# Two-layer transformer with local, cross and retention attention, MLP and mixture-of-experts

A Trainium2 kernel in raw Bass, and a series of changes to it. Each change is traced through the code, then its result is given.

The kernel keeps 16 tiles of 128 tokens by 256 features in SBUF and passes them through five attention layers and three feed-forward layers. `pipeline` skews the stages of a tile over steps: in step s an engine works on tiles s - 1 to s + 3, first written out, then in a hardware loop of two steps per trip. PE does transposes, projections and value sums into PSUM banks, ScalarE and VectorE move them out and do softmax and norms, GpSimd computes inverse roots, masks and residual bases, and SP issues the loads and stores. Each engine has its own instruction stream, and all order between engines comes from named semaphores. Most of their thresholds are computed by `reached`, `n_reached` and `units` from the number of increments per tile and layer.

## The inputs

The reference program's inputs, by name, type and shape:

~~~text
x: float32 [16, 128, 256]
ctx_1024: float32 [16, 128, 256]
mask_BxS2_bf0: bool [16, 128]
L0_attn_ln1_g: float32 [256]
L0_attn_ln1_b: float32 [256]
L0_attn_w_qkv: float32 [256, 768]
L0_attn_b_qkv: float32 [768]
L0_attn_w_out: float32 [256, 256]
L0_attn_b_out: float32 [256]
L0_attn_ln2_g: float32 [256]
L0_attn_ln2_b: float32 [256]
L0_attn_w1: float32 [256, 1024]
L0_attn_b1: float32 [1024]
L0_attn_w2: float32 [1024, 256]
L0_attn_b2: float32 [256]
L0_xattn_Wq: float32 [256, 256]
L0_xattn_bq: float32 [256]
L0_xattn_Wk: float32 [256, 256]
L0_xattn_bk: float32 [256]
L0_xattn_Wv: float32 [256, 256]
L0_xattn_bv: float32 [256]
L0_xattn_Wo: float32 [256, 256]
L0_xattn_bo: float32 [256]
L0_ffn_norm1_w: float32 [256]
L0_ffn_norm2_w: float32 [256]
L0_ffn_wq: float32 [256, 256]
L0_ffn_wk: float32 [256, 256]
L0_ffn_wv: float32 [256, 256]
L0_ffn_wo: float32 [256, 256]
L0_ffn_router_w: float32 [256, 8]
L0_ffn_sh_gate: float32 [256, 512]
L0_ffn_sh_up: float32 [256, 512]
L0_ffn_sh_down: float32 [512, 256]
L0_ffn_e_gate: float32 [8, 256, 512]
L0_ffn_e_up: float32 [8, 256, 512]
L0_ffn_e_down: float32 [8, 512, 256]
L1_attn_WQ: float32 [16, 16, 256]
L1_attn_WK: float32 [16, 16, 256]
L1_attn_WV: float32 [16, 16, 256]
L1_attn_WO: float32 [256, 256]
L1_attn_gamma: float32 [256]
L1_attn_beta: float32 [256]
L1_xattn_Wq: float32 [256, 256]
L1_xattn_bq: float32 [256]
L1_xattn_Wk: float32 [256, 256]
L1_xattn_bk: float32 [256]
L1_xattn_Wv: float32 [256, 256]
L1_xattn_bv: float32 [256]
L1_xattn_Wo: float32 [256, 256]
L1_xattn_bo: float32 [256]
L1_ffn_gate_w: float32 [16, 256]
L1_ffn_gate_b: float32 [16]
L1_ffn_We1: float32 [16, 256, 128]
L1_ffn_be1: float32 [16, 128]
L1_ffn_We2: float32 [16, 128, 256]
L1_ffn_be2: float32 [16, 256]
L1_ffn_We3: float32 [16, 256, 128]
L1_ffn_be3: float32 [16, 128]
L1_ffn_ws1: float32 [256, 256]
L1_ffn_bs1: float32 [256]
L1_ffn_ws2: float32 [256, 256]
L1_ffn_bs2: float32 [256]
L1_ffn_ws3: float32 [256, 256]
L1_ffn_bs3: float32 [256]
~~~

## The kernel

This version passes the check below. Parts that the changes do not touch are left out, as marked.

~~~python
import numpy as np
import concourse.bass as bass
from concourse import mybir
from contextlib import ExitStack
P = 128
D = 256
KC = D // P
NT = 16
H = 16
HD = D // H
HB = 4
NG = H // HB
VW = HD + 1
BIG = 1e30
FAR = 3e38
W_QKV, W_O = 0, KC * 3 * D
W_COLS = W_O + KC * D
ATT0, XATT0, ATT1, RET, XATT1 = range(5)
CROSS = (XATT0, XATT1)
ROTARY = (XATT0, RET)
TWO_NORMS = (ATT0, ATT1)
BRANCH = (ATT0, ATT1)
OUT_BIAS = (ATT0, XATT0, XATT1)
MLP, MOE0, MOE1 = range(3)
F_EXPERTS = {MLP: 2, MOE0: 9, MOE1: 18}
F_CHUNKS = {MLP: 4, MOE0: 4, MOE1: 1}
F_ROUTED = {MLP: 0, MOE0: 8, MOE1: 16}
GROUPS, GT = 4, 4
GN = GT * P
VEC = ["ln1_g", "ln1_b", "bq0", "bk0", "ln2_g", "ln2_b", "xbq", "xbk", "n1_w", "n2_w", "gamma",
       "beta", "ybq", "ybk"]
ROW = ["bv0", "bo0", "b2", "xbv", "xbo", "ybv", "ybo"]
C_ID, C_CAUSAL, C_BAND, C_HEAD, C_IOTA, C_CLAMP, C_ZKEYS = 0, 128, 256, 384, 388, 404, 405
C_ROT = 406
C_DECAY = C_ROT + 2 * 2 * 4 * P
C_COLS = C_DECAY + H * P
# ... lines 37 to 39 left out
def constants():
    c = np.zeros((P, C_COLS), np.float32)
    i = np.arange(P)
    c[:, C_ID:C_ID + P] = np.eye(P)
    c[:, C_CAUSAL:C_CAUSAL + P] = np.where(i[None] <= i[:, None], 0.0, -BIG)
    c[:, C_BAND:C_BAND + P] = np.where((i[None] <= i[:, None]) & (i[:, None] - i[None] <= 64), 0.0, -BIG)
    for j in range(HB):
        c[:, C_HEAD + j] = (i // HD) % HB == j
    c[:, C_IOTA:C_IOTA + 16] = np.arange(16)
    c[:, C_CLAMP] = np.where(i < 64, 0.0, FAR)
    c[:, C_ZKEYS] = np.where(i < 64, 64.0, 0.0)
    half = HD // 2
    pos = np.arange(P, dtype=np.float32)
    pair = (i % HD) // 2
    sign = np.where(i % 2 == 0, -1.0, 1.0).astype(np.float32)
    vec = (np.arange(0, HD, 2, dtype=np.float32) + np.float32(0.4 * HD)) / np.float32(1.4 * HD)
    power = (np.arange(-(P // 2), P - P // 2, dtype=np.float32)) / np.float32(128)
    scale = (vec[None] ** power[:, None]).astype(np.float32)
    inv = (1.0 / np.float32(10000.0) ** (np.arange(half, dtype=np.float32) / np.float32(half))).astype(np.float32)
    ang = pos[:, None] * inv[None]
    rot = c[:, C_ROT:C_DECAY].reshape(P, 2, 2, 4, P)
    for m, sc in ((0, scale), (1, scale), (2, 1 / scale), (3, 1 / scale)):
        rot[:, 0, 0, m] = (np.cos(ang) * sc).T[pair]
        rot[:, 0, 1, m] = (np.sin(ang) * sc).T[pair] * sign[:, None]
    angle = (np.float32(10.0) ** (np.float32(-4.0) * (np.arange(0, HD, 2, dtype=np.float32) / HD))).astype(np.float32)
    ang = pos[:, None] * angle[None]
    rot[:, 1, 0, :] = np.cos(ang).T[pair][:, None]
    rot[:, 1, 1, :] = (np.sin(ang).T[pair] * sign[:, None])[:, None]
    g = (1.0 - 2.0 ** (-5.0 - np.arange(H))).astype(np.float32)
    diff = i[None, :] - i[:, None]
    dec = np.exp(np.maximum(diff, 0)[:, None, :].astype(np.float32) * np.log(g)[None, :, None])
    c[:, C_DECAY:] = (dec * (diff >= 0)[:, None, :]).reshape(P, H * P)
    return c
class Tile:
    def __init__(self, l, t, p):
        self.l, self.t, self.p = l, t, p
    def back(self, d):
        if isinstance(self.t, int) and self.t < d:
            return Tile(self.l - 1, self.t - d + NT, (self.p + d) % 2) if self.l else None
        return Tile(self.l, self.t - d, (self.p + d) % 2)
SOME = {"var2": TWO_NORMS, "rstd2": TWO_NORMS, "v_norm": TWO_NORMS, "base_sb": (ATT0, XATT0, ATT1, XATT1),
        "swapped": ROTARY, "zmax_sb": (ATT0,), "zero_exp": (ATT0,), "pad_mask": (XATT0,), "pad_in": (XATT0,), "gn_var": (RET,),
        "gn_eps": (RET,), "gn_rstd": (RET,)}
PER_TILE = {"scores_out": (NG,) * 5, "p_sub": (NG, NG, NG, 0, NG), "probs": (NG, NG, NG, 0, NG),
            "pT_out": (NG, NG, NG, 0, NG), "pT_sb": (NG, NG, NG, 0, NG), "ret_sb": (0, 0, 0, NG, 0),
            "dve_ln": (2, 1, 1, 1, 1), "dve_sm": (2 * NG, NG, NG, 0, NG),
            "dve_o": (2, 1, 1, 4, 1), "pool_r": (2, 1, 2, 1, 1), "pool_m": (0, 3, 0, 3, 0)}
def increments(name, l):
    if name in PER_TILE:
        return PER_TILE[name][l]
    return int(l in SOME.get(name, range(5)))
def reached(name, tile, k=None):
    per = increments(name, tile.l)
    base = sum(increments(name, l) * NT for l in range(tile.l))
    return tile.t * per + (base + (per if k is None else k))
def build(nc, A):
    f32, bf16, u32, u8 = mybir.dt.float32, mybir.dt.bfloat16, mybir.dt.uint32, mybir.dt.uint8
    ALU, ACT, AX = mybir.AluOpType, mybir.ActivationFunctionType, mybir.AxisListType
    ctx = ExitStack()
    with ctx:
        def sb(name, shape, dt=f32):
            return ctx.enter_context(nc.sbuf_tensor(name, shape, dt))
# ... lines 102 to 155 left out
        ps = ctx.enter_context(nc.psum_tensor("ps", [P, 8, 512], f32))
        B_O, B_T, B_QK, B_VY = 4, 5, 6, 7
        ident = const[:, C_ID:C_ID + P]
        head_mask = const[:, C_HEAD:C_HEAD + HB]
        iota = const[:, C_IOTA:C_IOTA + 16]
        def vec(name, c):
            return vecs[:, VEC.index(name), c:c + 1]
        def row(name):
            return rows[:, ROW.index(name), :]
        S = {}
        def sem(name):
            if name not in S:
                S[name] = ctx.enter_context(nc.semaphore(name))
            return S[name]
        for name in ("var1 rstd1 u_norm var2 rstd2 v_norm base_sb uT_out hT_sb qk_out v_out qk_sb swapped km_sb va_sb "
                     "scores_out p_sub probs pT_out pT_sb ret_sb pv_out zero_exp o_norm oT_out oT_sb y_out x_done "
                     "ctx_in0 ctx_in1 pad_mask pad_in gn_var gn_rstd zmax_sb gn_eps dve_ln dve_sm dve_o pool_r pool_m "
                     "n_sq n_var n_rstd n_norm n_base n_out n_sb fT_sb lg_out lg_sb dve_n pool_n "
                     "x_in0 x_in1 x_in2 x_in3 const_in late_in w_att0 w_att1 w_att2 w_att3 w_att4 w_ffn0 w_ffn1 setup passed gate gate_p gate_done comb_out comb_sb bias_out bias_done "
                     "gate_out up_out act_done hid_done down_out acc_done comb_e_sb act_gate stored").split():
            sem(name)
        def wait(eng, name, tile, k=None):
            if tile is not None:
                eng.wait_ge(S[name], reached(name, tile, k))
        def wait_apart(eng, *waits):
            for name, n in waits:
                eng.wait_ge(S[name], n)
            eng.sem_inc(S["passed"], 1)
        def n_reached(name, f, t, k=None):
            per = {"dve_n": 1}.get(name, 1)
            layers = {"n_base": (MLP, MOE0), "lg_out": (MOE0, MOE1), "lg_sb": (MOE0, MOE1)}.get(name, (MLP, MOE0, MOE1))
            return t * per + NT * per * sum(1 for g in layers if g < f) + (per if k is None else k)
        def pipeline(eng, layers, step):
            first, end = NT * layers[0], NT * (layers[-1] + 1)
            def written_out(a, b):
                for s in range(a, b):
                    step({d: Tile((s + d) // NT, (s + d) % NT, (s + d) % 2) for d in range(-1, 4) if first <= s + d < end})
            for l in layers:
                written_out(NT * l - 3 if l == layers[0] else NT * l, NT * l + 3)
                with eng.Fori(0, 5) as i:
                    for j in range(2):
                        step({d: Tile(l, i * 2 + (3 + j + d), (3 + j + d) % 2) for d in range(-1, 4)})
                written_out(NT * l + 13, NT * (l + 1))
            written_out(end, end + 1)
        def norm_pipeline(eng, step):
            for s in range(-1, 3):
                step({d: (s + d, (s + d) % 2) for d in (-1, 0, 1) if 0 <= s + d < NT})
            with eng.Fori(0, 6) as i:
                for j in range(2):
                    step({d: (i * 2 + (3 + j + d), (3 + j + d) % 2) for d in (-1, 0, 1)})
            for s in range(15, 17):
                step({d: (s + d, (s + d) % 2) for d in (-1, 0, 1) if 0 <= s + d < NT})
        def experts(eng, f, body):
            n = F_EXPERTS[f]
            body(0, 0)
            pairs_ = (n - 1) // 2
            if pairs_ > 1:
                with eng.Fori(0, pairs_) as i:
                    for j in range(2):
                        body(i * 2 + (1 + j), (1 + j) % 2)
            else:
                pairs_ = 0
            for e in range(1 + 2 * pairs_, n):
                body(e, e % 2)
        def before(f):
            return sum(F_EXPERTS[g] for g in range(f))
        def buffer(f, p):
            return (before(f) + p) % 2
        def weights_in(eng, f, e, p):
            b = buffer(f, p)
            if isinstance(e, int):
                eng.wait_ge(S["w_ffn%d" % b], 16 * ((before(f) + e - b) // 2 + 1))
            else:
                eng.wait_ge(S["w_ffn%d" % b], (e - p) * 8 + 16 * ((before(f) + p - b) // 2 + 1))
        def units(name, f, e, g, k):
            def per(fl):
# ... lines 232 to 242 left out
        LAST = {MLP: ATT0, MOE0: ATT1, MOE1: XATT1}
        block = ctx.enter_context(nc.Block())
        @block.sync
        def _(sp):
            xv = A["x"].rearrange("s t d -> t s d")
            sp.dma_start(x_all[:, 0:GT, :], xv[:, 0:GT, :]).then_inc(S["x_in0"], 16)
            sp.dma_start(const[:, 0:C_ROT], A["const"][:, 0:C_ROT]).then_inc(S["const_in"], 16)
            sp.dma_start(vecs[:], A["vecs"].rearrange("p (v c) -> p v c", c=KC)).then_inc(S["const_in"], 16)
            sp.dma_start(rows[:], A["rows"].rearrange("a (r d) -> a r d", d=D).to_broadcast([P, len(ROW), D])).then_inc(S["const_in"], 16)
            sp.dma_start(w_att[:, ATT0, :], A["w_att"][ATT0]).then_inc(S["w_att0"], 16)
            for g in range(1, GROUPS):
                sp.dma_start(x_all[:, g * GT:(g + 1) * GT, :], xv[:, g * GT:(g + 1) * GT, :]).then_inc(S["x_in%d" % g], 16)
            sp.dma_start(const[:, C_ROT:C_COLS], A["const"][:, C_ROT:C_COLS]).then_inc(S["late_in"], 16)
            sp.dma_start(router[:], A["router"].rearrange("p (c e) -> p c e", c=KC)).then_inc(S["late_in"], 16)
            sp.dma_start(gate_b[:], A["gate_b"].to_broadcast([P, 16])).then_inc(S["late_in"], 16)
            sp.dma_start(be2[:], A["be2"]).then_inc(S["late_in"], 16)
            sp.dma_start(pad_u8[:], A["pad"].rearrange("(a s) k -> a s k", a=1).to_broadcast([P, NT, P])).then_inc(S["late_in"], 16)
            for l in range(1, 5):
                sp.dma_start(w_att[:, l, :], A["w_att"][l]).then_inc(S["w_att%d" % l], 16)
            def load_experts(f):
                def load(e, p):
                    if not isinstance(e, int) or before(f) + e >= 2:
                        if isinstance(e, int) and e < 2:
                            q = f - 1
                            sp.wait_ge(S["down_out"], units("down_out", q, F_EXPERTS[q] - 2 + e, GROUPS - 1, GT))
                        else:
                            sp.wait_ge(S["down_out"], units("down_out", f, e - 2, GROUPS - 1, GT))
                    src = A["w_f%d" % f]
                    src = src[e] if isinstance(e, int) else src[bass.ds(e, 1)].rearrange("a p n -> (a p) n")
                    sp.dma_start(w_ffn[:, buffer(f, p), 0:f_cols(f)], src).then_inc(S["w_ffn%d" % buffer(f, p)], 16)
                return load
            def load_ctx(layers):
                def step(at):
                    if 2 in at and at[2].l in CROSS:
                        wait(sp, "v_out", at[2].back(2))
                        src = A["ctxT"][at[2].t] if isinstance(at[2].t, int) else \
                            A["ctxT"][bass.ds(at[2].t, 1)].rearrange("a p n -> (a p) n")
                        sp.dma_start(ctxT[:, at[2].p].rearrange("p c k -> p (c k)"), src).then_inc(S["ctx_in%d" % at[2].p], 16)
                pipeline(sp, layers, step)
            experts(sp, MLP, load_experts(MLP))
            load_ctx((XATT0, ATT1))
            experts(sp, MOE0, load_experts(MOE0))
            load_ctx((RET, XATT1))
            experts(sp, MOE1, load_experts(MOE1))
            out = A["out"].rearrange("s t d -> t s d")
            for g in range(GROUPS):
                sp.wait_ge(S["acc_done"], units("acc_done", MOE1, F_EXPERTS[MOE1] - 1, g, GT))
                sp.dma_start(out[:, g * GT:(g + 1) * GT, :], x_all[:, g * GT:(g + 1) * GT, :]).then_inc(S["stored"], 16)
            sp.wait_ge(S["stored"], 16 * GROUPS)
        @block.gpsimd
        def _(pool):
            pool.wait_ge(S["const_in"], 48)
            for ins in (nc.gpsimd.memset(half_neg[:], -0.5), nc.gpsimd.memset(va[:], 1.0), nc.gpsimd.memset(grp[:], -FAR),
                        nc.gpsimd.memset(comb[:], 1.0), nc.gpsimd.tensor_copy(id_bf[:], ident),
                        nc.gpsimd.tensor_copy(mask_bf[:, 0], const[:, C_CAUSAL:C_CAUSAL + P]),
                        nc.gpsimd.tensor_copy(mask_bf[:, 1], const[:, C_BAND:C_BAND + P])):
                ins.then_inc(S["setup"], 1)
            pool.wait_ge(S["setup"], 7)
            def inverse_root(tile, which, p):
                var_, eps = ("var1", 1e-5) if which == 0 else ("var2", 1e-6 if tile.l == ATT1 else 1e-5)
                wait_apart(pool, (var_, reached(var_, tile)))
                nc.gpsimd.tensor_scalar(eps_sum[:, p], mv[:, p, 1:2], eps, None, ALU.add).then_inc(S["pool_r"], 1)
                wait(pool, "pool_r", tile, which + 1)
                nc.gpsimd.tensor_tensor(rstd[:, p, which:which + 1], eps_sum[:, p], half_neg[:, 0:1],
                                        ALU.pow).then_inc(S["rstd1" if which == 0 else "rstd2"], 1)
            def keys(tile):
                p = tile.p
                if tile.l in ROTARY:
                    r = const[:, C_ROT:C_DECAY].rearrange("p (l s m k) -> p l s m k", l=2, s=2, m=2 * KC)[:, ROTARY.index(tile.l)]
                    wait(pool, "qk_sb", tile)
                    nc.gpsimd.tensor_tensor(qk_cos[:], qk[:, p], r[:, 0], ALU.mult).then_inc(S["pool_m"], 1)
                    wait(pool, "swapped", tile)
                    nc.gpsimd.tensor_tensor(qk_swap[:], qk_swap[:], r[:, 1], ALU.mult).then_inc(S["pool_m"], 1)
                    wait(pool, "pool_m", tile, 2)
                    nc.gpsimd.tensor_tensor(qk[:, p], qk_cos[:], qk_swap[:], ALU.add).then_inc(S["pool_m"], 1)
                    wait_apart(pool, ("pool_m", reached("pool_m", tile, 3)))
                two = tile.back(2)
                wait_apart(pool, *[(n, reached(n, q)) for n, q in (("qk_sb", tile), ("scores_out", two)) if q is not None])
# ... lines 321 to 324 left out
                if tile.l == XATT0:
                    nc.gpsimd.tensor_copy(pad_bf[:, p:p + 1], pad_u8[:, at_tile(tile.t), :]).then_inc(S["pad_in"], 1)
                    wait_apart(pool, ("pad_in", reached("pad_in", tile)))
                    nc.gpsimd.tensor_scalar(pad_bf[:, p], pad_bf[:, p], -BIG, None, ALU.mult).then_inc(S["pad_mask"], 1)
            def base(tile):
                if tile.l == RET:
# ... lines 331 to 335 left out
                if tile.l == ATT1:
                    nc.gpsimd.tensor_copy(dst[:, t], src).then_inc(S["base_sb"], 1)
                else:
                    b = {ATT0: "bo0", XATT0: "xbo", XATT1: "ybo"}[tile.l]
                    nc.gpsimd.tensor_tensor(dst[:, t], src, row(b).unsqueeze(1), ALU.add).then_inc(S["base_sb"], 1)
            def step(at):
                if -1 in at and at[-1].l == RET:
                    tile = at[-1]
                    wait_apart(pool, ("gn_var", reached("gn_var", tile)))
                    nc.gpsimd.tensor_scalar(gn[:, tile.p, 1], gn[:, tile.p, 0], 1.0 / HD, 1e-5, ALU.mult,
                                            ALU.add).then_inc(S["gn_eps"], 1)
                    wait(pool, "gn_eps", tile)
                    nc.gpsimd.tensor_tensor(gn[:, tile.p, 2], gn[:, tile.p, 1], half_neg[:], ALU.pow).then_inc(S["gn_rstd"], 1)
                if 3 in at:
                    inverse_root(at[3], 0, at[3].p)
                    base(at[3])
                    if at[3].l in TWO_NORMS:
                        inverse_root(at[3], 1, at[3].p)
                if 1 in at:
                    keys(at[1])
            def norm_stage(f):
                def step(at):
                    if 1 in at:
                        t, p = at[1]
                        wait_apart(pool, ("n_var", n_reached("n_var", f, t)))
                        per, eps = (1.0 / D, 1e-6) if f == MOE0 else (1.0, 1e-5)
                        nc.gpsimd.tensor_scalar(eps_sum[:, p], mv[:, p, 1:2], per, eps, ALU.mult,
                                                ALU.add).then_inc(S["pool_n"], 1)
                        pool.wait_ge(S["pool_n"], n_reached("pool_n", f, t))
                        nc.gpsimd.tensor_tensor(rstd[:, p, 0:1], eps_sum[:, p], half_neg[:, 0:1], ALU.pow).then_inc(S["n_rstd"], 1)
                    if 0 in at:
                        t, p = at[0]
                        tt = at_tile(t)
                        wait_apart(pool, ("n_sb", n_reached("n_sb", f, t)))
                        nc.gpsimd.tensor_copy(fT[:, :, columns(t)], hT[:, p]).then_inc(S["fT_sb"], 1)
                        if f == MLP:
                            nc.gpsimd.tensor_tensor(x_all[:, tt], x_all[:, tt], r_all[:, tt], ALU.add).then_inc(S["gate_p"], 1)
                            wait_apart(pool, ("gate_p", t + 1))
                            nc.gpsimd.tensor_tensor(x_all[:, tt], x_all[:, tt], row("b2").unsqueeze(1), ALU.add).then_inc(S["n_base"], 1)
                        if f == MOE0:
                            nc.gpsimd.tensor_tensor(x_all[:, tt], x_all[:, tt], r_all[:, tt], ALU.add).then_inc(S["n_base"], 1)
# ... lines 377 to 388 left out
        def _(pe):
            mm, tr = nc.tensor.matmul, nc.tensor.transpose
            def scores(tile):
# ... lines 392 to 394 left out
                if tile.l == XATT0:
                    wait(pe, "pad_mask", tile)
                stationary = KC if tile.l == RET else 0
                for g in range(NG):
# ... lines 399 to 406 left out
            def turn_in(tile):
                wait(pe, "v_norm" if tile.l in TWO_NORMS else "u_norm", tile)
                wait(pe, "hT_sb", tile.back(1))
                wait(pe, "oT_sb", tile.back(4))
                src = v if tile.l in TWO_NORMS else u
                for c in range(KC):
                    last = tr(ps[:, B_T, c * P:(c + 1) * P], src[:, tile.p, c * P:(c + 1) * P], ident)
                last.then_inc(S["uT_out"], 1)
            def turn_out(tile, at):
                wait(pe, "o_norm", tile)
                if 2 not in at:
                    wait(pe, "hT_sb", last_of(tile))
                    wait(pe, "oT_sb", tile.back(1))
                for c in range(KC):
                    last = tr(ps[:, B_T, D + c * P:D + (c + 1) * P], o[:, tile.p, c * P:(c + 1) * P], ident)
                last.then_inc(S["oT_out"], 1)
            def last_of(tile):
                return tiles_of({ATT0: ATT0, XATT0: ATT1, ATT1: ATT1}.get(tile.l, XATT1), NT - 1)
            def project(tile):
                p = tile.p
                w = w_att[:, tile.l, W_QKV:W_O].rearrange("p (c n) -> p c n", c=KC)
                if isinstance(tile.t, int) and tile.t == 0:
                    pe.wait_ge(S["w_att%d" % tile.l], 16)
                wait(pe, "hT_sb", tile)
                if tile.l in CROSS:
                    pe.wait_ge(S["ctx_in%d" % p], (tile.t - p) * 8 + 16 + 16 * (NT // 2) * CROSS.index(tile.l))
                wait(pe, "qk_sb", tile.back(1))
                kv = ctxT if tile.l in CROSS else hT
                for m in range(2 * KC):
                    for c in range(KC):
                        src = hT if m < KC else kv
                        last = mm(ps[:, B_QK, m * P:(m + 1) * P], w[:, c, m * P:(m + 1) * P], src[:, p, c, :],
                                  start=(c == 0), stop=(c == KC - 1))
                last.then_inc(S["qk_out"], 1)
                wait(pe, "va_sb", tile.back(1))
                wait(pe, "x_done", tile.back(3))
                for c in range(KC):
                    last = mm(ps[:, B_VY, 0:D], kv[:, p, c, :], w[:, c, 2 * D:3 * D], start=(c == 0), stop=(c == KC - 1))
                last.then_inc(S["v_out"], 1)
            def out_project(tile, at):
                w = w_att[:, tile.l, W_O:W_COLS].rearrange("p (c n) -> p c n", c=KC)
                wait(pe, "oT_sb", tile)
                if 1 not in at:
                    wait(pe, "va_sb", last_of(tile))
                    wait(pe, "x_done", tile.back(1))
                for c in range(KC):
                    last = mm(ps[:, B_VY, D:2 * D], oT[:, tile.p, c, :], w[:, c, :], start=(c == 0), stop=(c == KC - 1))
                last.then_inc(S["y_out"], 1)
            def weigh_values(tile):
                p = tile.p
                def values(g):
                    wait(pe, "ret_sb" if tile.l == RET else "pT_sb", tile, g + 1)
                    for j in range(HB):
                        h = g * HB + j
                        last = mm(ps[:, B_O, h * VW:(h + 1) * VW], probsT[:, g, j, :], va[:, p, h, :], start=True, stop=True)
                    if g == NG - 1:
                        last.then_inc(S["pv_out"], 1)
                for g in range(NG):
# ... lines 465 to 469 left out
                    if g == 0:
                        wait(pe, "va_sb", tile)
                        wait(pe, "o_norm", tile.back(1))
                    if g:
                        values(g - 1)
                values(NG - 1)
            def step(at):
                if 0 in at:
                    scores(at[0])
                if 2 in at:
                    turn_in(at[2])
                if -1 in at:
                    turn_out(at[-1], at)
                if 1 in at:
                    project(at[1])
                if -1 in at:
                    out_project(at[-1], at)
                if 0 in at:
                    weigh_values(at[0])
            def norm_stage(f):
                def step(at):
                    if 0 in at:
                        t, p = at[0]
                        pe.wait_ge(S["n_norm"], n_reached("n_norm", f, t))
                        if not (isinstance(t, int) and t == 0):
                            pe.wait_ge(S["n_sb"], n_reached("n_sb", f, t - 1))
                        for c in range(KC):
                            last = tr(ps[:, B_T, c * P:(c + 1) * P], v[:, p, c * P:(c + 1) * P], ident)
                        last.then_inc(S["n_out"], 1)
                    if -1 in at and f != MLP:
                        t, p = at[-1]
                        w = router[:, :, 0:8] if f == MOE0 else router[:, :, 8:24]
                        pe.wait_ge(S["n_sb"], n_reached("n_sb", f, t))
                        if not (isinstance(t, int) and t == 0):
                            pe.wait_ge(S["lg_sb"], n_reached("lg_sb", f, t - 1))
                        for c in range(KC):
                            last = mm(ps[:, B_O, 0:F_ROUTED[f]], hT[:, p, c, :], w[:, c, :], start=(c == 0), stop=(c == KC - 1))
                        last.then_inc(S["lg_out"], 1)
# ... lines 508 to 570 left out
            pe.wait_ge(S["const_in"], 48)
            pe.wait_ge(S["setup"], 7)
            pipeline(pe, (ATT0,), step)
            norm_stage(MLP)
# ... lines 575 to 584 left out
        def _(act):
            def copy(dst, src, scale=None, bias=None):
                if scale is None and bias is None:
                    return nc.scalar.activation(dst, src, ACT.Copy)
                return nc.scalar.activation(dst, src, ACT.Identity, scale=1.0 if scale is None else scale,
                                            bias=0.0 if bias is None else bias)
            def exp(tile, g):
                if tile.l != RET:
                    wait(act, "p_sub", tile, g + 1)
                    nc.scalar.activation(probs[:, g], probs[:, g], ACT.Exp, scale=HD ** -0.5).then_inc(S["probs"], 1)
            def exp_zero_keys(tile):
                if tile.l == ATT0:
                    wait(act, "zmax_sb", tile)
                    nc.scalar.activation(den[:, tile.p], zmax[:, tile.p], ACT.Exp, scale=HD ** -0.5).then_inc(S["zero_exp"], 1)
            def turn_in(tile):
                p = tile.p
                wait(act, "uT_out", tile)
                wait(act, "oT_out", tile.back(3))
                wait(act, "v_out", tile.back(2))
                gain, shift = {ATT0: ("ln1_g", "ln1_b"), ATT1: ("n1_w", None)}.get(tile.l, (None, None))
                if gain is None:
                    last = copy(hT[:, p].rearrange("p c k -> p (c k)"), ps[:, B_T, 0:D])
                else:
                    for c in range(KC):
                        last = copy(hT[:, p, c], ps[:, B_T, c * P:(c + 1) * P], vec(gain, c), shift and vec(shift, c))
                last.then_inc(S["hT_sb"], 1)
            def turn_out(tile):
                p = tile.p
                wait(act, "oT_out", tile)
                wait(act, "y_out", tile.back(2))
                if tile.l == RET:
                    for c in range(KC):
# ... lines 617 to 620 left out
            def queries_keys(tile):
                p = tile.p
                wait(act, "qk_out", tile)
                wait(act, "scores_out", tile.back(2))
                names = {ATT0: ("bq0", "bk0"), XATT0: ("xbq", "xbk"), XATT1: ("ybq", "ybk")}.get(tile.l)
                if names is None:
# ... lines 627 to 631 left out
            def turned_probs(tile, g):
                if tile.l != RET:
                    last = tile.back(1)
                    wait(act, "pT_out", tile, g + 1)
                    if g == 0:
                        wait(act, "pv_out", last)
                    copy(probsT[:, g].rearrange("p h k -> p (h k)"), ps[:, g, :]).then_inc(S["pT_sb"], 1)
            def step(at):
                if 0 in at:
                    exp(at[0], 0)
                    exp(at[0], 1)
                if 2 in at:
                    turn_in(at[2])
                if -1 in at:
                    turn_out(at[-1])
                if 0 in at:
                    exp(at[0], 2)
                    exp(at[0], 3)
                    exp_zero_keys(at[0])
                if 1 in at:
                    queries_keys(at[1])
                if 0 in at:
                    for g in range(NG):
                        turned_probs(at[0], g)
            def norm_stage(f):
                def step(at):
                    if 0 in at:
                        t, p = at[0]
                        act.wait_ge(S["n_out"], n_reached("n_out", f, t))
                        if not isinstance(t, int) or t >= 2:
                            act.wait_ge(S["fT_sb"], n_reached("fT_sb", f, t - 2))
                            if f != MLP:
                                act.wait_ge(S["lg_out"], n_reached("lg_out", f, t - 2))
                        if f == MOE1:
                            last = copy(hT[:, p].rearrange("p c k -> p (c k)"), ps[:, B_T, 0:D])
                        else:
                            for c in range(KC):
                                last = copy(hT[:, p, c], ps[:, B_T, c * P:(c + 1) * P], vec("ln2_g" if f == MLP else "n2_w", c),
                                            vec("ln2_b", c) if f == MLP else None)
                        last.then_inc(S["n_sb"], 1)
                norm_pipeline(act, step)
            def gate(f):
                E = F_ROUTED[f]
                act.wait_ge(S["gate_p"], NT + (1 if f == MOE0 else 3))
                nc.scalar.activation(sc[:, :, 0:E], pr[:, :, 0:E], ACT.Exp).then_inc(S["act_gate"], 1)
                if f == MOE0:
                    act.wait_ge(S["gate_p"], NT + 2)
                    nc.scalar.activation(w12[:, :, 1:2], w12[:, :, 0:1], ACT.Exp).then_inc(S["act_gate"], 1)
            def feed_forward(f):
                n = F_CHUNKS[f]
                def body(e, p):
                    for g in range(GROUPS):
                        for fc in range(n):
                            q = g * n + fc
                            act.wait_ge(S["gate_out"], units("gate_out", f, e, g, fc + 1))
                            src = ps[:, q % 2, :]
                            b = KC * P * n + n * D if f == MLP else 2 * KC * P + D
# ... lines 689 to 714 left out
            for g in range(GROUPS):
                act.wait_ge(S["comb_out"], g + 1)
                if g:
                    act.wait_ge(S["bias_out"], g)
                copy(combT[:].rearrange("p j k -> p (j k)"), ps[0:18, B_T, :]).then_inc(S["comb_sb"], 1)
            feed_forward(MOE1)
        @block.vector
        def _(dve):
# ... lines 723 to 766 left out
            def shift(tile, g):
# ... lines 768 to 770 left out
                if tile.l == RET:
                    if g == 0:
                        wait(dve, "pv_out", tile.back(1))
                    tt(probsT[:, g], bank, const[:, C_DECAY + g * GN:C_DECAY + (g + 1) * GN].rearrange("p (h k) -> p h k", h=HB),
                       ALU.mult).then_inc(S["ret_sb"], 1)
                    return
                m = negmax[:, p, g * HB:(g + 1) * HB]
                k = 2 if tile.l == ATT0 else 1
                nc.vector.tensor_reduce(m, bank, AX.X, ALU.max, negate=True).then_inc(S["dve_sm"], 1)
                wait(dve, "dve_sm", tile, k * g + 1)
                if tile.l == ATT0:
                    ts(m, m, const[:, C_CLAMP:C_CLAMP + 1], None, ALU.min).then_inc(S["dve_sm"], 1)
                    wait(dve, "dve_sm", tile, k * g + 2)
                last = tile.back(1)
                if last is not None and last.l != RET:
                    wait(dve, "pT_out", last, g + 1)
                tt(probs[:, g], bank, m.unsqueeze(2).to_broadcast([P, HB, P]), ALU.add).then_inc(S["p_sub"], 1)
            def zero_keys(tile):
                if tile.l == ATT0:
                    wait(dve, "zero_exp", tile.back(2))
                    ts(zmax[:, tile.p], negmax[:, tile.p], 0.0, None, ALU.min).then_inc(S["zmax_sb"], 1)
            def values(tile):
                p = tile.p
                wait(dve, "v_out", tile)
                wait(dve, "y_out", tile.back(2))
                wait(dve, "pv_out", tile.back(2))
                dst = va[:, p, :, 0:HD]
                src = ps[:, B_VY, 0:D].rearrange("p (h d) -> p h d", h=H)
                b = {ATT0: "bv0", XATT0: "xbv", XATT1: "ybv"}.get(tile.l)
                if b is None:
                    nc.vector.tensor_copy(dst, src).then_inc(S["va_sb"], 1)
                else:
                    tt(dst, src, row(b).rearrange("p (h d) -> p h d", h=H), ALU.add).then_inc(S["va_sb"], 1)
            def swap(tile):
                if tile.l in ROTARY:
                    prev = tile.back(1)
                    free = [("pool_m", reached("pool_m", prev, 3))] if prev is not None and prev.l in ROTARY else []
                    wait_apart(dve, ("qk_sb", reached("qk_sb", tile)), *free)
                    nc.vector.stream_shuffle(qk_swap[:], qk[:, tile.p], [i ^ 1 for i in range(32)]).then_inc(S["swapped"], 1)
            def attended(tile):
                p = tile.p
                O = ps[:, B_O, 0:H * VW].rearrange("p (h d) -> p h d", h=H)
                oh = o[:, p].rearrange("p (h d) -> p h d", h=H)
                wait(dve, "pv_out", tile)
                wait(dve, "oT_out", tile.back(2))
                def link(ins, k):
                    ins.then_inc(S["dve_o"], 1)
                    wait(dve, "dve_o", tile, k)
                if tile.l == RET:
                    g = gn[:, p]
# ... lines 821 to 824 left out
                    nc.vector.tensor_reduce(g[:, 0], gsq[:].rearrange("p (h d) -> p h d", h=H), AX.X,
                                            ALU.add).then_inc(S["gn_var"], 1)
                    return
                total, k = O[:, :, HD], 1
# ... lines 829 to 837 left out
            def head_norm(tile):
                if tile.l == RET:
                    oh = o[:, tile.p].rearrange("p (h d) -> p h d", h=H)
                    wait(dve, "gn_rstd", tile)
                    tt(oh, oh, gn[:, tile.p, 2].unsqueeze(2).to_broadcast([P, H, HD]), ALU.mult).then_inc(S["o_norm"], 1)
            def residual(tile):
                dst = (r_tile if tile.l in BRANCH else x_tile)(tile.t)
                wait(dve, "y_out", tile)
                if tile.l != RET:
                    wait(dve, "base_sb", tile)
                tt(dst, ps[:, B_VY, D:2 * D], dst, ALU.add).then_inc(S["x_done"], 1)
            def step(at):
                if -1 in at:
                    attended(at[-1])
                if 3 in at:
                    variance(at[3])
                if 0 in at:
                    shift(at[0], 0)
                if -1 in at:
                    head_norm(at[-1])
                if 0 in at:
                    shift(at[0], 1)
                if 3 in at:
                    normalise(at[3])
                    if at[3].l in TWO_NORMS:
                        second_variance(at[3])
                if 0 in at:
                    shift(at[0], 2)
                    shift(at[0], 3)
                    zero_keys(at[0])
                if 3 in at:
                    second_norm(at[3])
                if 1 in at:
                    swap(at[1])
                    values(at[1])
                if -1 in at:
                    residual(at[-1])
            def norm_stage(f):
                def step(at):
                    src = x_tile if f == MOE1 else r_tile
                    if 1 in at:
                        t, p = at[1]
                        if f == MOE0:
                            if not isinstance(t, int) or t >= 2:
                                dve.wait_ge(S["n_out"], n_reached("n_out", f, t - 2))
                            tt(v[:, p], src(t), src(t), ALU.mult).then_inc(S["n_sq"], 1)
                            dve.wait_ge(S["n_sq"], t + 1)
                            nc.vector.tensor_reduce(mv[:, p, 1:2], v[:, p], AX.X, ALU.add).then_inc(S["n_var"], 1)
                        else:
                            moments(src(t), p, "n_var", "dve_n", (f // 2) * NT + t + 1)
                    if 0 in at:
                        t, p = at[0]
                        dve.wait_ge(S["n_rstd"], n_reached("n_rstd", f, t))
                        if not isinstance(t, int) or t >= 2:
                            dve.wait_ge(S["n_out"], n_reached("n_out", f, t - 2))
                        if f == MOE0:
                            ins = ts(v[:, p], src(t), rstd[:, p, 0:1], None, ALU.mult)
                        else:
                            ins = ts(v[:, p], src(t), mv[:, p, 0:1], rstd[:, p, 0:1], ALU.subtract, ALU.mult)
                        ins.then_inc(S["n_norm"], 1)
                    if -1 in at and f != MLP:
                        t, p = at[-1]
                        E = F_ROUTED[f]
                        dve.wait_ge(S["lg_out"], n_reached("lg_out", f, t))
                        dst = lg[:, t, 0:E] if isinstance(t, int) else lg[:, at_tile(t), 0:E].rearrange("p a e -> p (a e)")
                        nc.vector.tensor_copy(dst, ps[:, B_O, 0:E]).then_inc(S["lg_sb"], 1)
# ... lines 904 to 912 left out
            def softmax(f):
                E = F_ROUTED[f]
# ... lines 915 to 976 left out
            def feed_forward(f):
# ... lines 978 to 1006 left out
                def body(e, p):
                    if f != MLP:
                        src = comb[:, :, e:e + 1] if isinstance(e, int) else comb[:, :, bass.ds(e, 1)]
                        nc.vector.tensor_copy(comb_e[:, p].unsqueeze(2), src).then_inc(S["comb_e_sb"], 1)
                    for g in range(GROUPS):
                        if f != MLP:
                            hidden(e, p, g)
                        if g:
                            if g == 1 and f != MLP:
                                dve.wait_ge(S["comb_e_sb"], e + (before(f) - F_EXPERTS[MLP] + 1))
                            add(e, p, g - 1)
                        elif not (isinstance(e, int) and e == 0):
                            add(e - 1, 1 - p, GROUPS - 1)
                if f != MOE1:
                    dve.wait_ge(S["n_base"], NT * (f + 1))
                experts(dve, f, body)
                n_e = F_EXPERTS[f] - 1
                add(n_e, n_e % 2, GROUPS - 1)
                dve.wait_ge(S["acc_done"], units("acc_done", f, n_e, GROUPS - 1, GT))
            dve.wait_ge(S["const_in"], 48)
            dve.wait_ge(S["setup"], 7)
            pipeline(dve, (ATT0,), step)
            norm_stage(MLP)
            feed_forward(MLP)
            dve.wait_ge(S["late_in"], 80)
            pipeline(dve, (XATT0, ATT1), step)
            norm_stage(MOE0)
            gate_moe0()
            feed_forward(MOE0)
            pipeline(dve, (RET, XATT1), step)
            norm_stage(MOE1)
            gate_moe1()
            expert_biases()
            feed_forward(MOE1)
def kernel(**inputs):
# ... lines 1042 to 1044 left out
    def chunked(w):
        return w.reshape(-1, P, w.shape[-1]).transpose(1, 0, 2).reshape(P, -1)
# ... lines 1047 to 1067 left out
                       + [(a[n + "ws1"][:, s], a[n + "ws3"][:, s], a[n + "ws2"][s], a[n + "bs1"][s], a[n + "bs3"][s]) for s in halves]])
    be2 = np.concatenate([a[n + "be2"], a[n + "bs2"][None], np.zeros((1, D), np.float32)])
    bq = a["L0_attn_b_qkv"]
    vectors = [a["L0_attn_ln1_g"], a["L0_attn_ln1_b"], bq[0:D], bq[D:2 * D], a["L0_attn_ln2_g"], a["L0_attn_ln2_b"],
               a["L0_xattn_bq"], a["L0_xattn_bk"], a["L0_ffn_norm1_w"], a["L0_ffn_norm2_w"], a["L1_attn_gamma"],
               a["L1_attn_beta"], a["L1_xattn_bq"], a["L1_xattn_bk"]]
    vecs = np.stack(vectors).reshape(len(VEC), KC, P).transpose(2, 0, 1).reshape(P, -1)
    rows = np.concatenate([bq[2 * D:], a["L0_attn_b_out"], a["L0_attn_b2"], a["L0_xattn_bv"], a["L0_xattn_bo"],
                           a["L1_xattn_bv"], a["L1_xattn_bo"]])[None]
    router = np.concatenate([a["L0_ffn_router_w"], a["L1_ffn_gate_w"].T], 1).reshape(KC, P, 24).transpose(1, 0, 2).reshape(P, -1)
    ctxT = a["ctx_1024"].transpose(0, 2, 1).reshape(NT, KC, P, P).transpose(0, 2, 1, 3).reshape(NT, P, KC * P)
    arrays = {"x": a["x"], "const": constants(), "vecs": vecs, "rows": rows, "router": router,
              "gate_b": a["L1_ffn_gate_b"][None], "be2": be2, "pad": a["mask_BxS2_bf0"], "w_att": w_att,
              "w_f0": w_mlp, "w_f1": w_moe0, "w_f2": w_moe1, "ctxT": ctxT}
    nc = _bacc.Bacc("TRN2", target_bir_lowering=False, num_devices=1)
    arrays = {"in_" + k: np.ascontiguousarray(v) for k, v in arrays.items()}
    A = {k[3:]: nc.dram_tensor(k, v.shape, mybir.dt.from_np(v.dtype), kind="ExternalInput").ap() for k, v in arrays.items()}
    A["out"] = nc.dram_tensor("out_0", (NT, P, D), mybir.dt.float32, kind="ExternalOutput").ap()
    build(nc, A)
    r = _run(nc, [arrays], core_ids=[0])
    return r.results[0]["out_0"]
~~~

## The check

Each version is built for the chip and then run in the instruction-level simulator with its race detector on. The run must end, and the outputs must be finite and agree with the reference within bounds. A version can fail by a data race (a PSUM bank conflict among them), a semaphore race, a deadlock, NaN or inf, wrong values, a read of memory that it has not written, or a refusal by the build. The simulator fills memory that was never written with NaN and refuses most reads of bytes that still belong to an earlier tile.

## Change 1, to the kernel above

~~~diff
--- before.py
+++ after.py
@@ -82,7 +82,7 @@
         "gn_eps": (RET,), "gn_rstd": (RET,)}
 PER_TILE = {"scores_out": (NG,) * 5, "p_sub": (NG, NG, NG, 0, NG), "probs": (NG, NG, NG, 0, NG),
             "pT_out": (NG, NG, NG, 0, NG), "pT_sb": (NG, NG, NG, 0, NG), "ret_sb": (0, 0, 0, NG, 0),
-            "dve_ln": (2, 1, 1, 1, 1), "dve_sm": (2 * NG, NG, NG, 0, NG),
+            "ctx_in": (0, 16, 0, 0, 16), "dve_ln": (2, 1, 1, 1, 1), "dve_sm": (2 * NG, NG, NG, 0, NG),
             "dve_o": (2, 1, 1, 4, 1), "pool_r": (2, 1, 2, 1, 1), "pool_m": (0, 3, 0, 3, 0)}
 def increments(name, l):
     if name in PER_TILE:
@@ -169,7 +169,7 @@
             return S[name]
         for name in ("var1 rstd1 u_norm var2 rstd2 v_norm base_sb uT_out hT_sb qk_out v_out qk_sb swapped km_sb va_sb "
                      "scores_out p_sub probs pT_out pT_sb ret_sb pv_out zero_exp o_norm oT_out oT_sb y_out x_done "
-                     "ctx_in0 ctx_in1 pad_mask pad_in gn_var gn_rstd zmax_sb gn_eps dve_ln dve_sm dve_o pool_r pool_m "
+                     "ctx_in pad_mask pad_in gn_var gn_rstd zmax_sb gn_eps dve_ln dve_sm dve_o pool_r pool_m "
                      "n_sq n_var n_rstd n_norm n_base n_out n_sb fT_sb lg_out lg_sb dve_n pool_n "
                      "x_in0 x_in1 x_in2 x_in3 const_in late_in w_att0 w_att1 w_att2 w_att3 w_att4 w_ffn0 w_ffn1 setup passed gate gate_p gate_done comb_out comb_sb bias_out bias_done "
                      "gate_out up_out act_done hid_done down_out acc_done comb_e_sb act_gate stored").split():
@@ -198,11 +198,11 @@
                 written_out(NT * l + 13, NT * (l + 1))
             written_out(end, end + 1)
         def norm_pipeline(eng, step):
-            for s in range(-1, 3):
+            for s in range(-1, 1):
                 step({d: (s + d, (s + d) % 2) for d in (-1, 0, 1) if 0 <= s + d < NT})
-            with eng.Fori(0, 6) as i:
+            with eng.Fori(0, 7) as i:
                 for j in range(2):
-                    step({d: (i * 2 + (3 + j + d), (3 + j + d) % 2) for d in (-1, 0, 1)})
+                    step({d: (i * 2 + (1 + j + d), (1 + j + d) % 2) for d in (-1, 0, 1)})
             for s in range(15, 17):
                 step({d: (s + d, (s + d) % 2) for d in (-1, 0, 1) if 0 <= s + d < NT})
         def experts(eng, f, body):
@@ -277,7 +277,7 @@
                         wait(sp, "v_out", at[2].back(2))
                         src = A["ctxT"][at[2].t] if isinstance(at[2].t, int) else \
                             A["ctxT"][bass.ds(at[2].t, 1)].rearrange("a p n -> (a p) n")
-                        sp.dma_start(ctxT[:, at[2].p].rearrange("p c k -> p (c k)"), src).then_inc(S["ctx_in%d" % at[2].p], 16)
+                        sp.dma_start(ctxT[:, at[2].p].rearrange("p c k -> p (c k)"), src).then_inc(S["ctx_in"], 16)
                 pipeline(sp, layers, step)
             experts(sp, MLP, load_experts(MLP))
             load_ctx((XATT0, ATT1))
@@ -429,7 +429,7 @@
                     pe.wait_ge(S["w_att%d" % tile.l], 16)
                 wait(pe, "hT_sb", tile)
                 if tile.l in CROSS:
-                    pe.wait_ge(S["ctx_in%d" % p], (tile.t - p) * 8 + 16 + 16 * (NT // 2) * CROSS.index(tile.l))
+                    wait(pe, "ctx_in", tile)
                 wait(pe, "qk_sb", tile.back(1))
                 kv = ctxT if tile.l in CROSS else hT
                 for m in range(2 * KC):
@@ -1077,7 +1077,7 @@
     router = np.concatenate([a["L0_ffn_router_w"], a["L1_ffn_gate_w"].T], 1).reshape(KC, P, 24).transpose(1, 0, 2).reshape(P, -1)
     ctxT = a["ctx_1024"].transpose(0, 2, 1).reshape(NT, KC, P, P).transpose(0, 2, 1, 3).reshape(NT, P, KC * P)
     arrays = {"x": a["x"], "const": constants(), "vecs": vecs, "rows": rows, "router": router,
-              "gate_b": a["L1_ffn_gate_b"][None], "be2": be2, "pad": a["mask_BxS2_bf0"], "w_att": w_att,
+              "gate_b": a["L1_ffn_gate_b"][None], "be2": be2, "pad": a["mask_BxS2_bf0"].view(np.uint8), "w_att": w_att,
               "w_f0": w_mlp, "w_f1": w_moe0, "w_f2": w_moe1, "ctxT": ctxT}
     nc = _bacc.Bacc("TRN2", target_bir_lowering=False, num_devices=1)
     arrays = {"in_" + k: np.ascontiguousarray(v) for k, v in arrays.items()}
~~~

The change replaces `ctx_in0` and `ctx_in1` with one semaphore `ctx_in`, counted through a new `PER_TILE` entry, moves two written-out steps of `norm_pipeline` into its loop, and passes `pad` as uint8. Two things are to be checked: whether PE's threshold on `ctx_in` can be met only once that tile's own `ctxT` load has landed, and whether every loop wait in `norm_pipeline` stays valid at the new first iteration.

`increments("ctx_in", l)` is 16 for `XATT0` and 0 for `ATT0`, so `wait(pe, "ctx_in", tile)` asks for 16 at `XATT0` tile 0. In `load_ctx`, SP issues tile 0's load after `v_out` of `ATT0` tile 14 and tile 1's after `v_out` of `ATT0` tile 15. PE posts both before it projects `XATT0` tile 0, and no line holds the second load for the first.

Each load adds 16 to `ctx_in`, one per DMA engine. The Trainium skill's page "DMA: Bandwidth & Descriptors" states that of two transfers in flight on one semaphore, one can fill the other's count. Eight engines that have finished both loads make 16 while the other eight still owe their shares of tile 0, so PE can read `ctxT[:, p]` for tile 0 before it has landed.

`norm_pipeline` now enters its loop at step 1 with tiles 0, 1 and 2. Thresholds at index -1 come to -1 + 16k + 1 = 16k for k earlier layers, which those layers have already supplied. That place holds; the `ctx_in` wait is the race.

Verdict: it fails with a semaphore race.

Result: the version failed with a semaphore race.

~~~text
SemaphoreRace: PE (I-2649) waits for semaphore $128 ctx_in >= 16, which can be met by SP (I-72) (incremented it to 16) and also by SP (I-74) (incremented it to 32): on hardware the wait may pass after either.
~~~

## Change 2, to the kernel above

~~~diff
--- before.py
+++ after.py
@@ -169,7 +169,7 @@
             return S[name]
         for name in ("var1 rstd1 u_norm var2 rstd2 v_norm base_sb uT_out hT_sb qk_out v_out qk_sb swapped km_sb va_sb "
                      "scores_out p_sub probs pT_out pT_sb ret_sb pv_out zero_exp o_norm oT_out oT_sb y_out x_done "
-                     "ctx_in0 ctx_in1 pad_mask pad_in gn_var gn_rstd zmax_sb gn_eps dve_ln dve_sm dve_o pool_r pool_m "
+                     "ctx_in pad_mask pad_in gn_var gn_rstd zmax_sb gn_eps dve_ln dve_sm dve_o pool_r pool_m "
                      "n_sq n_var n_rstd n_norm n_base n_out n_sb fT_sb lg_out lg_sb dve_n pool_n "
                      "x_in0 x_in1 x_in2 x_in3 const_in late_in w_att0 w_att1 w_att2 w_att3 w_att4 w_ffn0 w_ffn1 setup passed gate gate_p gate_done comb_out comb_sb bias_out bias_done "
                      "gate_out up_out act_done hid_done down_out acc_done comb_e_sb act_gate stored").split():
@@ -198,11 +198,11 @@
                 written_out(NT * l + 13, NT * (l + 1))
             written_out(end, end + 1)
         def norm_pipeline(eng, step):
-            for s in range(-1, 3):
+            for s in range(-1, 1):
                 step({d: (s + d, (s + d) % 2) for d in (-1, 0, 1) if 0 <= s + d < NT})
-            with eng.Fori(0, 6) as i:
+            with eng.Fori(0, 7) as i:
                 for j in range(2):
-                    step({d: (i * 2 + (3 + j + d), (3 + j + d) % 2) for d in (-1, 0, 1)})
+                    step({d: (i * 2 + (1 + j + d), (1 + j + d) % 2) for d in (-1, 0, 1)})
             for s in range(15, 17):
                 step({d: (s + d, (s + d) % 2) for d in (-1, 0, 1) if 0 <= s + d < NT})
         def experts(eng, f, body):
@@ -277,7 +277,7 @@
                         wait(sp, "v_out", at[2].back(2))
                         src = A["ctxT"][at[2].t] if isinstance(at[2].t, int) else \
                             A["ctxT"][bass.ds(at[2].t, 1)].rearrange("a p n -> (a p) n")
-                        sp.dma_start(ctxT[:, at[2].p].rearrange("p c k -> p (c k)"), src).then_inc(S["ctx_in%d" % at[2].p], 16)
+                        sp.dma_start(ctxT[:, at[2].p].rearrange("p c k -> p (c k)"), src).then_inc(S["ctx_in"], 16)
                 pipeline(sp, layers, step)
             experts(sp, MLP, load_experts(MLP))
             load_ctx((XATT0, ATT1))
@@ -429,7 +429,7 @@
                     pe.wait_ge(S["w_att%d" % tile.l], 16)
                 wait(pe, "hT_sb", tile)
                 if tile.l in CROSS:
-                    pe.wait_ge(S["ctx_in%d" % p], (tile.t - p) * 8 + 16 + 16 * (NT // 2) * CROSS.index(tile.l))
+                    wait(pe, "ctx_in", tile)
                 wait(pe, "qk_sb", tile.back(1))
                 kv = ctxT if tile.l in CROSS else hT
                 for m in range(2 * KC):
@@ -1077,7 +1077,7 @@
     router = np.concatenate([a["L0_ffn_router_w"], a["L1_ffn_gate_w"].T], 1).reshape(KC, P, 24).transpose(1, 0, 2).reshape(P, -1)
     ctxT = a["ctx_1024"].transpose(0, 2, 1).reshape(NT, KC, P, P).transpose(0, 2, 1, 3).reshape(NT, P, KC * P)
     arrays = {"x": a["x"], "const": constants(), "vecs": vecs, "rows": rows, "router": router,
-              "gate_b": a["L1_ffn_gate_b"][None], "be2": be2, "pad": a["mask_BxS2_bf0"], "w_att": w_att,
+              "gate_b": a["L1_ffn_gate_b"][None], "be2": be2, "pad": a["mask_BxS2_bf0"].view(np.uint8), "w_att": w_att,
               "w_f0": w_mlp, "w_f1": w_moe0, "w_f2": w_moe1, "ctxT": ctxT}
     nc = _bacc.Bacc("TRN2", target_bir_lowering=False, num_devices=1)
     arrays = {"in_" + k: np.ascontiguousarray(v) for k, v in arrays.items()}
~~~

The change replaces `ctx_in0` and `ctx_in1` with one semaphore `ctx_in`, waited on through `reached`, moves two written-out steps of `norm_pipeline` into its loop, and passes `pad` as uint8. Two things are to be checked: whether every loop wait in `norm_pipeline` stays valid at the new first iteration, and whether `reached("ctx_in", tile)` gives a count that means that tile's `ctxT` load has landed.

The loop of `norm_pipeline` now covers steps 1 to 14 in 7 trips of two, between written-out steps -1, 0 and 15, 16. At its first step the tiles are 0, 1 and 2. The waits at `t - 2` for tile 1, and on `lg_sb` at `t - 1` for tile 0, use index -1, so `n_reached` gives -1 + 16k + 1 = 16k with k earlier layers. Those layers have posted 16k, so the waits are valid.

`ctx_in` stands in neither `PER_TILE` nor `SOME`, so `increments` returns 1 for every layer. `reached` for `XATT0` tile 0 is 0 + 16 + 1 = 17, while each load adds 16. SP issues the loads of tiles 0 and 1 after `v_out` of `ATT0` tiles 14 and 15, with no wait on the first load between them, so the counter climbs one engine at a time to 32.

Count 17 lies inside that climb: 9 from tile 0 and 8 from tile 1 reach it with 7 engines' shares of tile 0 outstanding. Tile 2 asks for 19, already below 32. The threshold does not mean a landed load.

Verdict: it fails with a semaphore race.

Result: the version failed with a semaphore race.

~~~text
SemaphoreRace: PE (I-2649) waits for semaphore $128 ctx_in >= 17, which can be met part-way through SP (I-72) (incremented it to 16), SP (I-74) (incremented it to 32): on hardware the wait may pass before all of it has landed.
~~~

## Change 3, to the kernel above

~~~diff
--- before.py
+++ after.py
@@ -599,7 +599,6 @@
             def turn_in(tile):
                 p = tile.p
                 wait(act, "uT_out", tile)
-                wait(act, "oT_out", tile.back(3))
                 wait(act, "v_out", tile.back(2))
                 gain, shift = {ATT0: ("ln1_g", "ln1_b"), ATT1: ("n1_w", None)}.get(tile.l, (None, None))
                 if gain is None:
@@ -792,7 +791,6 @@
             def values(tile):
                 p = tile.p
                 wait(dve, "v_out", tile)
-                wait(dve, "y_out", tile.back(2))
                 wait(dve, "pv_out", tile.back(2))
                 dst = va[:, p, :, 0:HD]
                 src = ps[:, B_VY, 0:D].rearrange("p (h d) -> p h d", h=H)
~~~

The change removes ScalarE's wait on `oT_out` before `turn_in` copies from PSUM and VectorE's wait on `y_out` before `values` reads PSUM. Two things are to be checked: whether ScalarE's read of bank `B_T` stays apart from PE's `turn_out` transposes into that bank, and whether VectorE's read of bank `B_VY` stays apart from PE's `out_project` matmuls into that bank.

In a step s, PE runs `turn_in(at[2])`, which writes `ps[:, B_T, 0:D]` and posts `uT_out`, then `turn_out(at[-1])`, which writes `ps[:, B_T, D:2D]`. With `D = 256` both halves fill one bank of 512 floats. While `2 in at`, `turn_out` waits only on `o_norm`. ScalarE's `turn_in` for tile s + 2 now waits on `uT_out`, posted before those transposes, and on `v_out` of tile s, posted in step s - 1. At s = 1 it can copy tile 3 while PE transposes tile 0 into the same bank. The Trainium skill's page "PSUM — Partial Sum Buffer" makes two engines in one bank and quadrant a collision, even on disjoint columns.

`out_project` likewise writes `B_VY` columns `D:2 * D` after `project` has posted `v_out`, and `values` reads columns `0:D` with only `v_out` and an earlier step's `pv_out` behind it. That is a second fault in the same step. PE posts that `v_out` only after `turn_out`, so PE's writes into `B_T` come first.

Verdict: it fails with a data race.

Result: the version failed with a data race.

~~~text
PsumBankConflict: PSUM bank conflict (core 0): Activation READ(ps) and the earlier PE WRITE(ps) both use PSUM bank 5, partitions 0-31, and nothing orders them: the earlier instruction is PE instruction #78 and engine Activation is only synchronized with PE instructions through #76. Two engines may not access one 2048-byte PSUM bank within the same 32-partition quadrant at the same time, reads included and whether or not their bytes overlap (here partitions 0-127 on PE and 0-127 on Activation): the bank is one single-ported RAM per partition and the hardware does not arbitrate. On trn2 the NEFF runs to completion and NRT reports TRAINIUM_NC_ERROR_TYPE_PSUM_COLLISION (NRT_EXEC_COMPLETED_WITH_ERR, code 1004), a colliding read can return corrupted data and a colliding Activation or DVE write is mostly dropped; measured for every pairing of a PE write, an Activation read or write and a DVE read or write in one block, clean across quadrants and across banks. Order the two with a semaphore wait, or put them on different banks. (neuron-cc's scheduler fences such pairs, in a pass concourse does not run; Tile serializes the accesses to each PSUM bank.)
[cut]
~~~

## Change 4, to the kernel above

~~~diff
--- before.py
+++ after.py
@@ -1024,7 +1024,7 @@
                 add(n_e, n_e % 2, GROUPS - 1)
                 dve.wait_ge(S["acc_done"], units("acc_done", f, n_e, GROUPS - 1, GT))
             dve.wait_ge(S["const_in"], 48)
-            dve.wait_ge(S["setup"], 7)
+            dve.wait_ge(S["setup"], 2)
             pipeline(dve, (ATT0,), step)
             norm_stage(MLP)
             feed_forward(MLP)
@@ -1077,7 +1077,7 @@
     router = np.concatenate([a["L0_ffn_router_w"], a["L1_ffn_gate_w"].T], 1).reshape(KC, P, 24).transpose(1, 0, 2).reshape(P, -1)
     ctxT = a["ctx_1024"].transpose(0, 2, 1).reshape(NT, KC, P, P).transpose(0, 2, 1, 3).reshape(NT, P, KC * P)
     arrays = {"x": a["x"], "const": constants(), "vecs": vecs, "rows": rows, "router": router,
-              "gate_b": a["L1_ffn_gate_b"][None], "be2": be2, "pad": a["mask_BxS2_bf0"], "w_att": w_att,
+              "gate_b": a["L1_ffn_gate_b"][None], "be2": be2, "pad": a["mask_BxS2_bf0"].view(np.uint8), "w_att": w_att,
               "w_f0": w_mlp, "w_f1": w_moe0, "w_f2": w_moe1, "ctxT": ctxT}
     nc = _bacc.Bacc("TRN2", target_bir_lowering=False, num_devices=1)
     arrays = {"in_" + k: np.ascontiguousarray(v) for k, v in arrays.items()}
~~~

The change lowers VectorE's opening wait on `setup` from 7 to 2 and passes `pad` as uint8. Two things are to be checked: whether a `setup` count of 2 means that the `half_neg` and `va` memsets have both finished before `values` writes `va`, and whether VectorE's later accesses to `grp`, `comb` and the other setup buffers are ordered behind their GpSimd writes by other waits.

GpSimd issues seven setup instructions, `memset(half_neg[:], -0.5)` first and `memset(va[:], 1.0)` second, each adding 1 to `setup`. The Trainium skill's page "GPSIMD Engine Reference" says that a core starts an instruction after finishing its share of the one before, and that an instruction completes once all eight cores are done. The third therefore cannot complete before the second, and a count of 2 means that `half_neg` and `va` are written.

PE runs `pe.wait_ge(S["setup"], 7)` ahead of `pipeline(pe, (ATT0,), step)`. VectorE's first `values` waits on `v_out`, which PE posts only after that, so everything VectorE issues from there on stands behind all seven writes. Before it, VectorE's `step` runs only the norms of tiles 0 to 2. `gate_moe0()`, `gate_moe1()`, `expert_biases()` and the `comb` copy in `body` follow `pipeline(dve, (ATT0,), step)`. GpSimd's own `ALU.pow` reads of `half_neg` follow its wait for 7.

The SP queue casts nothing, so `pad` already had one-byte elements, and the view keeps shape and bytes. Every access stays ordered.

Verdict: it passes the check.

Result: the version passed the check.

## Change 5, to the kernel above

~~~diff
--- before.py
+++ after.py
@@ -792,7 +792,6 @@
             def values(tile):
                 p = tile.p
                 wait(dve, "v_out", tile)
-                wait(dve, "y_out", tile.back(2))
                 wait(dve, "pv_out", tile.back(2))
                 dst = va[:, p, :, 0:HD]
                 src = ps[:, B_VY, 0:D].rearrange("p (h d) -> p h d", h=H)
@@ -1077,7 +1076,7 @@
     router = np.concatenate([a["L0_ffn_router_w"], a["L1_ffn_gate_w"].T], 1).reshape(KC, P, 24).transpose(1, 0, 2).reshape(P, -1)
     ctxT = a["ctx_1024"].transpose(0, 2, 1).reshape(NT, KC, P, P).transpose(0, 2, 1, 3).reshape(NT, P, KC * P)
     arrays = {"x": a["x"], "const": constants(), "vecs": vecs, "rows": rows, "router": router,
-              "gate_b": a["L1_ffn_gate_b"][None], "be2": be2, "pad": a["mask_BxS2_bf0"], "w_att": w_att,
+              "gate_b": a["L1_ffn_gate_b"][None], "be2": be2, "pad": a["mask_BxS2_bf0"].view(np.uint8), "w_att": w_att,
               "w_f0": w_mlp, "w_f1": w_moe0, "w_f2": w_moe1, "ctxT": ctxT}
     nc = _bacc.Bacc("TRN2", target_bir_lowering=False, num_devices=1)
     arrays = {"in_" + k: np.ascontiguousarray(v) for k, v in arrays.items()}
~~~

The change removes VectorE's wait on `y_out` in `values`, ahead of its read of `ps[:, B_VY, 0:D]`, and passes `pad` as a uint8 view. Two things are to be checked: whether the uint8 view keeps the shape and bytes that the load into `pad_u8` expects, and whether the remaining waits keep that read apart from PE's `out_project` writes to bank `B_VY`.

`pad` is loaded into `pad_u8` by `sp.dma_start`, and a DMA issued from SP cannot cast, so the source already has one-byte elements. `.view(np.uint8)` on such an array keeps its 16 by 128 shape and its bytes, and the rearrange and `to_broadcast([P, NT, P])` still fit. That place holds.

In a step s, PE runs `project(at[1])`, whose value matmuls write `ps[:, B_VY, 0:D]` and post `v_out`. It then runs `out_project(at[-1])`, which writes `ps[:, B_VY, D:2 * D]` and posts `y_out`. Two halves of 256 floats make one 2 KiB bank. While `1 in at`, `out_project` waits only on `oT_sb`, not on `va_sb`.

VectorE's `values` for tile s + 1 keeps `v_out`, posted by a matmul ahead of `out_project`, and `pv_out` of tile s - 1, posted in step s - 1. `residual`, which waits on `y_out`, comes after `values`. At s = 1 VectorE can read tile 2's values while PE writes tile 0's output into the same bank and quadrants, which PSUM does not arbitrate.

Verdict: it fails with a data race.

Result: the version failed with a data race.

~~~text
PsumBankConflict: PSUM bank conflict (core 0): DVE READ(ps) and the earlier PE WRITE(ps) both use PSUM bank 7, partitions 0-31, and nothing orders them: the earlier instruction is PE instruction #90 and engine DVE is only synchronized with PE instructions through #88. Two engines may not access one 2048-byte PSUM bank within the same 32-partition quadrant at the same time, reads included and whether or not their bytes overlap (here partitions 0-127 on PE and 0-127 on DVE): the bank is one single-ported RAM per partition and the hardware does not arbitrate. On trn2 the NEFF runs to completion and NRT reports TRAINIUM_NC_ERROR_TYPE_PSUM_COLLISION (NRT_EXEC_COMPLETED_WITH_ERR, code 1004), a colliding read can return corrupted data and a colliding Activation or DVE write is mostly dropped; measured for every pairing of a PE write, an Activation read or write and a DVE read or write in one block, clean across quadrants and across banks. Order the two with a semaphore wait, or put them on different banks. (neuron-cc's scheduler fences such pairs, in a pass concourse does not run; Tile serializes the accesses to each PSUM bank.)
[cut]
~~~
